# A change to a kernel

A Trainium2 kernel in raw Bass. Each change is traced through the code before it is run; then its result is given, and at the end why.

## The inputs

From the reference program:

~~~python
kernel_name = 'mk_gnn_ffn_d2_gnn_r32_637e79'
~~~

The reference program's inputs, by name, type and shape:

~~~text
x: float32 [3125, 256]
src: int32 [53125]
dst: int32 [53125]
L0_gnn_W: float32 [256, 256]
L0_gnn_att_src: float32 [4, 64]
L0_gnn_att_dst: float32 [4, 64]
L0_gnn_bias: float32 [256]
L0_ffn_W_gat: float32 [256, 16]
L0_ffn_att_src: float32 [4, 4]
L0_ffn_att_dst: float32 [4, 4]
L0_ffn_b_gat: float32 [16]
L0_ffn_ln_gamma: float32 [16]
L0_ffn_ln_beta: float32 [16]
L0_ffn_W1: float32 [4, 256, 512]
L0_ffn_b1: float32 [4, 512]
L0_ffn_W2: float32 [4, 512, 256]
L0_ffn_b2: float32 [4, 256]
L0_ffn_edge_index: int32 [2, 32768]
L1_gnn_W_in: float32 [256, 256]
L1_gnn_b_in: float32 [256]
L1_gnn_W_agg: float32 [3, 256, 256]
L1_gnn_W_self: float32 [3, 256, 256]
L1_gnn_b_hid: float32 [3, 256]
L1_gnn_W_out: float32 [256, 256]
L1_gnn_b_out: float32 [256]
L1_ffn_router_w: float32 [8, 256]
L1_ffn_w1: float32 [8, 256, 256]
L1_ffn_b1: float32 [8, 256]
L1_ffn_w2: float32 [8, 256, 256]
L1_ffn_b2: float32 [8, 256]
~~~

## The kernel

This version passes the check below. Parts that the changes do not touch are left out, as marked.

~~~python
import numpy as np
import concourse.bass as bass
from concourse import mybir
from contextlib import ExitStack, contextmanager
FP32 = mybir.dt.float32
F32R = mybir.dt.float32r
I32 = mybir.dt.int32
ALU = mybir.AluOpType
ACT = mybir.ActivationFunctionType
AX = mybir.AxisListType.X
RMAX = bass.bass_isa.ReduceOp.max
N, D = 3125, 256
P, T = 125, 25
G, J = 5, 5
HEADS = 4
E1 = 53125
C1 = 416
Q = 4
B1 = C1 // Q
C1P = C1 + 2 * Q
E2 = 32768
C2 = E2 // 128
B2 = C2 // Q
C2P = C2 + 2 * Q
PAD = N
CW = 450
NG = 7
CC = CW * NG
CELLS = (N + 1) * CC
ROWS = N + 1
KQ = 5
MSG = 260
TAB = 264
TRASH_MARK = 1024.0
NOW = 2
LATER = (Q - NOW) * B1
BESIDE = 3
BEFORE = LATER - BESIDE * B2
EXACT = 4096
HALF = CC // 2
MERGES = 2 * T
class Chain:
    def __init__(self, eng, sem):
        self.eng, self.sem, self.base, self.k = eng, sem, 0, 0
    def __call__(self, ins):
        ins.then_inc(self.sem, 1)
        self.k += 1
        self.eng.wait_ge(self.sem, self.base + self.k)
    @contextmanager
    def loop(self, turns, per):
        base, k = self.base, self.k
        with self.eng.Fori(0, turns) as i:
            self.base, self.k = base + (i * per + k), 0
            yield i
            assert self.k == per, (self.k, per)
        self.base, self.k = base, k + turns * per
def build_model(nc, x, src, dst, gat_W, gat_as, gat_ad, gat_b, rt_W, rt_as, rt_ad, rt_b, rt_gamma, rt_beta,
                f0_W1, f0_b1, f0_W2, f0_b2, rt_edges, gn_Win, gn_bin, gn_Wagg, gn_Wself, gn_bhid, gn_Wout,
                gn_bout, f1_router, f1_W1, f1_b1, f1_W2, f1_b2, out):
    ctx = ExitStack()
    with ctx:
        def sb(name, shape, dt=FP32):
            return ctx.enter_context(nc.sbuf_tensor(name, shape, dt))
        def shared(name, shape, later):
            def aligned(n):
                return -(-n // 32) * 32
            sizes = [aligned(4 * int(np.prod(sh[1:]))) for _, sh, _ in later]
            size = max(aligned(4 * int(np.prod(shape[1:]))), sum(sizes))
            with nc.sbuf_tensor(name, [shape[0], size // 4], FP32) as first:
                pass
            views = [sb(n, sh, dt) for n, sh, dt in later]
            if size > sum(sizes):
                sb(name + "_rest", [shape[0], (size - sum(sizes)) // 4])
            return [first] + views
        def sem(name):
            return ctx.enter_context(nc.semaphore(name))
        counts = [nc.dram_tensor(f"counts{k}", [CELLS + 128, 1], FP32).ap() for k in range(2)]
        sums = [nc.dram_tensor(f"sums{k}", [ROWS + 128, MSG], FP32).ap() for k in range(2)]
        tab_src = nc.dram_tensor("tab_src", [ROWS, TAB], FP32).ap()
        rt_src = nc.dram_tensor("rt_src", [N, 24], FP32).ap()
        X = sb("X", [P, T, D])
        BIG1, Z_hi = shared("BIG1", [128, T * TAB], [("Z_hi", [P, T, D], F32R)])
        BIG2, *piece = shared("BIG2", [128, KQ * KQ * CW], [(f"piece{k}", [P, KQ, CW], F32R) for k in range(KQ)])
        XT = sb("XT", [128, 2, CC])
        FW, Z_lo, Wagg = shared("FW", [128, 8192], [("Z_lo", [P, T, D], F32R), ("Wagg", [128, 3, 2, D], FP32)])
        RD = sb("RD", [128, CC])
# ... lines 87 to 100 left out
        bin_T = sb("bin_T", [128, 2])
        bhid_T = sb("bhid_T", [128, 3, 2])
        ident = sb("ident", [128, 128])
        ones = sb("ones", [128, 128])
        lower = sb("lower", [128, 128])
        dupw = sb("dupw", [128, 128])
        tie = sb("tie", [128, 8, 8])
        iota_i = sb("iota_i", [128, P], I32)
        iota_f = sb("iota_f", [128, P])
        pidx_i = sb("pidx_i", [128, 3], I32)
        pidx_f = sb("pidx_f", [128, 3])
        lane = pidx_f[:, 2:3]
        flag = sb("flag", [128, 8], I32)
        stats = sb("stats", [P, T, 6])
        ln = sb("ln", [P, 8, T])
        small = sb("small", [P, 10, T, HEADS])
        amax = sb("amax", [P, 2, HEADS])
        s16 = sb("s16", [P, 3, T, 16])
        tab2 = sb("tab2", [P, T, 24])
# ... lines 120 to 124 left out
        def column(k, dt=FP32):
            first = k * C1P if k < 7 else CC + (k - 7) * C1P
            part = xt_flat[:, first:first + C1P]
            return part if dt == FP32 else part.bitcast(dt)
        e_src, e_dst = column(0, I32), column(1, I32)
        src_f, dst_f, key_f, off_row, off_cell, dst_p, dst_t, div_f = (column(k) for k in range(2, 10))
# ... lines 131 to 134 left out
        hrow = BIG1[0:P, 0:T * D].rearrange("p (t h c) -> p t h c", h=HEADS, c=64)
        def carve(big, at, shape):
            size = int(np.prod(shape))
            names = "abcd"[:len(shape)]
            view = big[:, at:at + size].rearrange(
                f"p ({' '.join(names)}) -> p {' '.join(names)}", **dict(zip(names, shape)))
            return view, at + size
        at = 0
        gath, at = carve(BIG2, at, [2, Q, TAB])
        same, at = carve(BIG2, at, [2, Q, 128])
        msg, at = carve(BIG2, at, [2, Q, MSG])
        msum, at = carve(BIG2, at, [2, Q, MSG])
        samek, at = carve(BIG2, at, [Q, 128])
        diag, at = carve(BIG2, at, [3, Q, 128])
        owner, at = carve(BIG2, at, [Q, 128])
        picked, at = carve(BIG2, at, [Q, T, 8])
        onet, at = carve(BIG2, at, [2, Q, T])
        scr = picked.rearrange("p q t c -> p (q t c)")[:, 0:Q * 128].rearrange("p (q n) -> p q n", q=Q)
        assert at <= KQ * KQ * CW
        slot_i = sb("slot_i", [128, 2, 3, Q], I32)
        slot_f = sb("slot_f", [128, 2, 6, Q])
        late_i = sb("late_i", [128, 2, BESIDE], I32)
        late_f = sb("late_f", [128, 2, BESIDE])
        wgt = sb("wgt", [128, 2, Q, HEADS])
        uve = sb("uve", [128, Q, 8])
        sums_sb = BIG2[0:P, 0:T * MSG].rearrange("p (t h c) -> p t h c", h=HEADS, c=65)
        sums1_sb = FW[0:P, 0:T * MSG]
        kept, _ = carve(FW, T * MSG, [2, 2 * (B1 + 1)])
        at = 0
        gath2, at = carve(BIG1, at, [2, Q, 24])
        onep, at = carve(BIG1, at, [2, Q, P])
        msg2, at = carve(BIG1, at, [Q, 20])
        spread, at = carve(BIG1, at, [2, Q, T, 20])
        pd, at = carve(BIG1, at, [C2P])
        td, at = carve(BIG1, at, [C2P])
        dd, at = carve(BIG1, at, [C2P])
        halves, at = carve(BIG1, at, [C2P])
# ... lines 172 to 175 left out
        hh, at = carve(BIG2, 0, [2, 4, J * P])
# ... lines 177 to 180 left out
        bank = [ctx.enter_context(nc.psum_tensor(f"bank{k}", [128, 512], FP32)) for k in range(8)]
# ... lines 182 to 194 left out
        consts2 = sem("consts2")
# ... lines 196 to 201 left out
        S = [{k: sem(f"{k}_{i}") for k in ("xn", "tr", "xT", "h", "hev")} for i in range(4)]
# ... lines 203 to 205 left out
        f_out = sem("f_out")
        tab_rdy = sem("tab_rdy")
        tab_st = sem("tab_st")
        gidx = sem("gidx")
        gat_s = [sem(f"gathered{s}") for s in range(2)]
        diag_rdy = sem("diag_rdy")
        bc_rdy = sem("bc_rdy")
        prep = sem("prep")
        compared = sem("compared")
        msg_rdy = sem("msg_rdy")
        agg_rdy = sem("agg_rdy")
        msum_rdy = sem("msum_rdy")
        row_sc = [sem(f"row_sc{k}") for k in range(2)]
        cell_sc = [sem(f"cell_sc{k}") for k in range(2)]
        own_rdy = sem("own_rdy")
        pick_mm = sem("pick_mm")
        pick_done = sem("pick_done")
        diag2_rdy = sem("diag2_rdy")
        bc2_rdy = sem("bc2_rdy")
        own2_rdy = sem("own2_rdy")
        pick2_mm = sem("pick2_mm")
        pick2_done = sem("pick2_done")
        mg_ld = [sem(f"mg_ld{k}") for k in range(2)]
        mg_st = [sem(f"mg_st{k}") for k in range(2)]
        mg_sum = sem("mg_sum")
# ... lines 231 to 246 left out
        EX = [{k: sem(f"{k}_e{i}") for k in ("up", "act", "dn", "acc")} for i in range(2)]
# ... lines 248 to 270 left out
        COUNTED = [16 * (1 + NOW * B1 + LATER // 2), 16 * (1 + LATER // 2)]
        LD_GN = 16 * (3 + 3)
# ... lines 273 to 275 left out
        def free(n, j):
            return n + (2 if j == 0 else 1)
        @block.sync
        def _(sp):
# ... lines 280 to 290 left out
            for k in range(2):
                sv = sums[k][0:N, :].rearrange("(p t) c -> p (t c)", t=T)
                for a in range(0, T * MSG, CC):
                    b = min(a + CC, T * MSG)
                    sp.dma_start(sv[:, a:b], zrow[0:P, 0:b - a]).then_inc(z_sums, 16)
                sp.dma_start(sums[k][N:N + 129, :].rearrange("(a b) c -> a (b c)", b=3), zrow[0:43, 0:3 * MSG]).then_inc(z_sums, 16)
            sp.dma_start(tab_src[N:N + 1, :], zrow[0:1, 0:TAB]).then_inc(z_sums, 16)
            def clear_rest(k):
                sp.dma_start(counts[k][N * CC:N * CC + CC + 128, 0].rearrange("(o n) -> o n", n=149), zrow[0:22, 0:149]).then_inc(z_counts[k], 16)
# ... lines 300 to 319 left out
            halves_of = counts[1][0:N * CC, 0].rearrange("(p m n) -> p m n", m=2 * T, n=HALF)
            with sp.Fori(0, 2 * T) as i:
                sp.wait_ge(prep, i * 2 + 1)
                sp.dma_start(halves_of[:, bass.ds(i, 1), :].rearrange("p o n -> p (o n)"), zrow[0:P, 0:HALF]).then_inc(z_counts[1], 16)
            clear_rest(1)
            for k in range(2):
                sp.wait_ge(row_sc[k], 16 * (2 * B1 + k))
            for s in range(2):
                sp.wait_ge(gat_s[s], 64 * (B1 // 2 + 1))
            sp.wait_ge(prep, B1 + 1)
            sp.wait_ge(pick_mm, B1 + 1)
            for k, to in enumerate((BIG2[0:P, 0:T * MSG], sums1_sb)):
                sp.dma_start(to.rearrange("p (t c) -> p t c", c=MSG), sums[k][0:N, :].rearrange("(p t) c -> p t c", t=T)).then_inc(ld_sums, 16)
            sp.wait_ge(rt_tab_rdy, 1)
            sp.dma_start(rt_src.rearrange("(p t) c -> p t c", t=T), tab2[:, :, :]).then_inc(rt_tab_st, 16)
            cells = counts[0][0:N * CC, 0].rearrange("(p k n) -> p k n", k=T, n=CC)
            def stream(q, g):
                for k in range(KQ):
                    if k < KQ - 1:
                        sp.wait_ge(pc_free, q * (KQ - 1) + (k + 1))
                    else:
                        sp.wait_ge(ag_mm, q + 1)
                    sp.dma_start(piece[k][:, :, :].bitcast(FP32), cells[:, KQ * k:KQ * k + KQ, bass.ds(g * CW, CW)]).then_inc(pc_ld[k], 16)
            sp.wait_ge(rt_agg, 2)
            for k in range(2):
# ... lines 345 to 356 left out
            with sp.Fori(0, G) as g:
                def fetch(i):
                    sp.wait_ge(mg_st[i % 2], g * (8 * per) + 16 * (i // 2 + 1))
                    sp.sem_inc(sp_steps, 1)
                    sp.wait_ge(mg_row, g * per + (i + 1))
                    for a, c in ((merge_a, 0), (merge_b, 1)):
                        sp.dma_start(a[i % 2], parts[c][:, bass.ds(g * per + i, 1), :].rearrange("p o n -> p (o n)")).then_inc(mg_ld[i % 2], 16)
                def put(i):
                    sp.wait_ge(mg_sum, g * per + (i + 1))
                    sp.dma_start(parts[0][:, bass.ds(g * per + i, 1), :].rearrange("p o n -> p (o n)"), merge_a[i % 2]).then_inc(mg_st[i % 2], 16)
                fetch(0)
                for i in range(1, per):
# ... lines 369 to 383 left out
            with sp.Fori(0, 3) as l:
                sp.wait_ge(gn_mm, l * NG + 1)
                sp.dma_start(Wself[:, :, :], gn_Wself[bass.ds(l, 1), :, :].rearrange("o (k p) n -> p (o k) n", p=128)).then_inc(ld_wself, 16)
                with sp.Fori(0, NG) as g:
                    stream(l * NG + g, g)
# ... lines 389 to 399 left out
        def _(pool):
# ... lines 401 to 414 left out
            pool.affine_select(out=tie[:, :, :], in_=tie[:, :, :], compare_op=ALU.is_gt, fill=0.0, base=0,
                               pattern=[[1, 8], [-1, 8]], channel_multiplier=0).then_inc(consts, 1)
            pool.iota(iota_i[:, :], pattern=[[1, P]], base=0, channel_multiplier=0).then_inc(consts, 1)
            pool.iota(pidx_i[:, 0:1], pattern=[[0, 1]], base=ROWS, channel_multiplier=1).then_inc(consts, 1)
            pool.iota(pidx_i[:, 1:2], pattern=[[0, 1]], base=CELLS, channel_multiplier=1).then_inc(consts, 1)
            pool.iota(pidx_i[:, 2:3], pattern=[[0, 1]], base=0, channel_multiplier=1).then_inc(consts, 1)
            pool.wait_ge(mx, 1)
            pool.partition_all_reduce(amax[:, 1, :], amax[:, 0, :], P, RMAX).then_inc(mxr, 1)
            def gather(s, j, table, buf, done):
                pool.indirect_dma_start(
                    out=buf[:, s, j, :], out_offset=None, in_=table,
                    in_offset=bass.IndirectOffsetOnAxis(ap=slot_i[:, s, 0, j:j + 1], axis=0)).then_inc(done[s], 16)
            first = (tab_src, gath, gat_s)
            pool.wait_ge(tab_st, 16)
# ... lines 429 to 433 left out
            pool.wait_ge(z_counts[0], 16 * (T + 1))
            def ahead(k, rows, cells):
                if rows:
                    pool.dma_start(sums[k][ROWS:ROWS + 1, :], zrow[0:1, 0:MSG]).then_inc(row_sc[k], 16)
                if cells:
                    pool.dma_start(counts[k][CELLS:CELLS + 128, 0].rearrange("(o n) -> o n", o=1), zrow[0:1, 0:128]).then_inc(cell_sc[k], 16)
            def count(k, cell, number):
                pool.indirect_dma_start(
                    out=counts[k], out_offset=bass.IndirectOffsetOnAxis(ap=cell, axis=0),
                    in_=number, in_offset=None, compute_op=ALU.add).then_inc(cell_sc[k], 16)
            pool.sem_inc(sc_done, 1)
            ahead(0, False, True)
            ahead(1, True, False)
            with pool.Fori(0, B1 // 2) as it:
                for s in range(2):
                    b = it * 2 + s
                    pool.wait_ge(gidx, b + 3)
                    pool.wait_ge(prep, b + 1)
                    pool.wait_ge(msum_rdy, b + 3)
                    pool.wait_ge(cell_sc[0], b * 32 + 16)
                    pool.sem_inc(pool_steps, 1)
                    for j in range(Q):
                        pool.indirect_dma_start(
                            out=sums[j % 2], out_offset=bass.IndirectOffsetOnAxis(ap=slot_i[:, s, 1, j:j + 1], axis=0),
                            in_=msum[:, s, j, :], in_offset=None, compute_op=ALU.add).then_inc(row_sc[j % 2], 16)
                        if j % 2 == 0:
                            count(0, slot_i[:, s, 2, j // 2:j // 2 + 1], slot_f[:, s, 0, j // 2:j // 2 + 1])
                        gather(s, j, *first)
                        pool.wait_ge(row_sc[(j + 1) % 2], b * 32 + 16 * (j // 2 + 1))
                        if j == 1:
                            pool.wait_ge(cell_sc[0], b * 32 + 32)
                        pool.sem_inc(pool_steps, 1)
                        if j == 0:
                            pool.sem_inc(sc_done, 1)
            for s in range(2):
                pool.wait_ge(gat_s[s], 64 * (B1 // 2 + 1))
            pool.wait_ge(z_counts[1], 16 * (2 * T + 1))
            ahead(1, False, True)
            pool.wait_ge(prep, B1 + 1)
            late_base = [16 * (1 + NOW * B1), 16]
            def fetch_late(s, m, n, turn):
                pool.tensor_copy(late_i[:, s, 0:n], kept[:, 0, bass.ds(m, n)])
                pool.tensor_copy(late_f[:, s, 0:n], kept[:, 1, bass.ds(m, n)]).then_inc(late_idx, 1)
                pool.wait_ge(late_idx, turn + 1)
                pool.sem_inc(pool_steps, 1)
            def count_late(s, i, k, earlier):
                pool.wait_ge(cell_sc[k], earlier * 16 + late_base[k])
                pool.sem_inc(pool_steps, 1)
                count(k, late_i[:, s, i:i + 1], late_f[:, s, i:i + 1])
# ... lines 483 to 516 left out
        def _(pe):
            mm = pe.matmul
            pe.wait_ge(consts, 13)
            def tiles(i, product=None, done=None):
                s = S[i]
                pe.sem_inc(s["tr"], 5)
                if product:
                    pe.sem_inc(s["h"], 2)
                with pe.Fori(0, G) as g:
                    def turn(j):
                        n = g * J + j
                        pe.wait_ge(s["xn"], n + 1)
                        pe.wait_ge(s["xT"], free(n, j))
                        for k in range(2):
                            last = pe.transpose(bank[j % 2][:, k * P:(k + 1) * P], xn_s[:, j, k * 128:(k + 1) * 128], ident[0:P, 0:P])
                        last.then_inc(s["tr"], 1)
                    def multiply(j):
                        n = g * J + j
                        pe.wait_ge(s["xT"], n + 3)
                        pe.wait_ge(s["hev"], free(n, j))
                        product(j).then_inc(s["h"], 1)
                    for j in range(J):
                        turn(j)
                        if product and j:
                            multiply(j - 1)
                    if product:
                        multiply(J - 1)
            def with_weights(w, width):
                def product(j):
                    for k in range(2):
                        last = mm(bank[2 + j % 2][0:P, 0:width], xT_s[:, j % 2, k, :], w[:, k, :], start=k == 0, stop=k == 1)
                    return last
                return product
            pe.wait_ge(ld_gat, 64)
            tiles(0, with_weights(Wg, D))
            def spread_numbers(banks):
                for k, bk in banks:
                    last = mm(bank[bk][:, :], ones[:, :], diag[:, k, :, :].rearrange("p q n -> p (q n)"), start=True, stop=True)
                return last
            def pick(b0):
                for j in range(Q):
                    last = mm(bank[b0 + j // 2][:, (j % 2) * T * 8:(j % 2 + 1) * T * 8], owner[0:P, j, :],
                              uv[:, :, :].rearrange("p t c -> p (t c)"), start=True, stop=True)
                return last
            rows = ((0, 0), (1, 1), (2, 6))
            pe.wait_ge(diag_rdy, 1)
            spread_numbers(rows).then_inc(bc_rdy, 1)
            pe.wait_ge(own_rdy, 1)
            pe.wait_ge(compared, 1)
            pick(6).then_inc(pick_mm, 1)
            with pe.Fori(0, B1 // 2) as it:
                for s in range(2):
                    b = it * 2 + s
                    pe.wait_ge(diag_rdy, b + 2)
                    pe.wait_ge(compared, b + 1)
                    pe.wait_ge(pick_done, b + 1)
                    spread_numbers(rows).then_inc(bc_rdy, 1)
                    pe.wait_ge(msg_rdy, b + 1)
                    pe.wait_ge(msum_rdy, b + 2)
                    for j in range(Q):
                        last = mm(bank[2 + j][:, 0:MSG], same[:, s, j, :], msg[:, s, j, :], start=True, stop=True)
                    last.then_inc(agg_rdy, 1)
                    pe.wait_ge(own_rdy, b + 2)
                    pick(6).then_inc(pick_mm, 1)
            pe.wait_ge(ld_rt, 128)
            tiles(1, with_weights(W16, 16))
            for_router = bank[0]
            zero_l, zero_r = RD[:, 0:P], RD[:, 0:T * 20]
            pe.sem_inc(spread_used, 2)
            pe.wait_ge(rt_tab_rdy, 1)
            mm(for_router[0:P, 0:T * 20], zero_l, zero_r, start=True, stop=False, skip_group_check=True).then_inc(rt_agg, 1)
            rows2 = ((0, 1),)
            pe.wait_ge(diag2_rdy, 1)
            spread_numbers(rows2).then_inc(bc2_rdy, 1)
            pe.wait_ge(own2_rdy, 1)
            pick(2).then_inc(pick2_mm, 1)
            pe.wait_ge(diag2_rdy, 2)
            spread_numbers(rows2).then_inc(bc2_rdy, 1)
            with pe.Fori(0, B2 // 2) as it:
                for s in range(2):
                    b = it * 2 + s
                    pe.wait_ge(diag2_rdy, b + 3)
                    pe.wait_ge(own2_rdy, b + 2)
                    spread_numbers(rows2).then_inc(bc2_rdy, 1)
                    pe.wait_ge(pick2_done, b + 1)
                    pick(2).then_inc(pick2_mm, 1)
                    pe.wait_ge(spread_rdy, b + 1)
                    for j in range(Q):
# ... lines 605 to 611 left out
                    def up(e):
                        for m in range(n_m):
                            c = e * n_m + m
                            a = 2 * (c % 2)
                            pe.wait_ge(s["act"], g * (n_e * n_m) + (c + 1))
                            for lo, width, bk in ((0, 3 * P, a), (3 * P, 2 * P, a + 1)):
                                for k in range(2):
                                    last = mm(bank[bk][:, 0:width], w1[:, e, k, m * 128:(m + 1) * 128],
                                              XT[:, k, bass.ds(g * (J * P) + lo, width)], start=k == 0, stop=k == 1)
                            last.then_inc(s["up"], 1)
                    def down(e):
                        pe.wait_ge(s["act"], g * (n_e * n_m) + ((e + 1) * n_m + 2))
                        for j in range(J):
                            c = e * J + j
                            pe.wait_ge(s["acc"], g * (n_e * J) + (c + 1))
                            for m in range(n_m):
                                last = mm(bank[4 + c % 2][0:P, 0:D], hh[:, e % 2, m, j * P:(j + 1) * P], w2[:, e, m, :],
                                          start=m == 0, stop=m == n_m - 1)
                            last.then_inc(s["dn"], 1)
# ... lines 631 to 642 left out
            with pe.Fori(0, NG) as g:
                pe.wait_ge(deg_ev, g + 1)
                mm(bank[7][:, 0:CW], ones[0:P, :], RD[0:P, bass.ds(g * CW, CW)], start=True, stop=True).then_inc(deg_mm, 1)
            pe.wait_ge(ld_gn, LD_GN)
            pe.wait_ge(ld_win, 16)
# ... lines 648 to 656 left out
            def tile_cols(k, t):
                return XT[:, k, 0:N].rearrange("p (a t) -> p t a", t=T)[:, t, :]
            pe.wait_ge(rd_done, 1)
            largest = pe.value_load(flag[0:1, 0:1])
            with pe.Fori(0, 3) as l:
# ... lines 662 to 670 left out
                with pe.Fori(0, NG) as g:
                    q = l * NG + g
                    def aggregate(dt):
                        for k in range(KQ):
                            pe.wait_ge(pc_ld[k], q * 16 + 16)
                            for r in range(KQ):
                                t = KQ * k + r
                                for f in range(2):
                                    for z in (Z_hi, Z_lo):
                                        last = mm(bank[4 + f][:, 0:CW], z[:, t, f * 128:(f + 1) * 128].bitcast(dt), piece[k][:, r, :].bitcast(dt),
                                                  start=t == 0 and z is Z_hi, stop=t == T - 1 and z is Z_lo)
                            last.then_inc(pc_free if k < KQ - 1 else ag_mm, 1)
                    pe.wait_ge(ag_read, q + 1)
                    pe.sem_inc(pe_steps, 1)
# ... lines 685 to 706 left out
        def _(act):
            step = Chain(act, act_chain)
            fn = act.activation
            def root(i):
                act.wait_ge(ln_var, i + 1)
                fn(ln[:, 3, :], ln[:, 2, :], ACT.Sqrt).then_inc(ln_std, 1)
            def tiles(i, wide=None, store=None):
                s = S[i]
                act.sem_inc(s["xT"], 2)
                if store:
                    act.sem_inc(s["hev"], 2)
                with act.Fori(0, G) as g:
                    def copy(j):
                        n = g * J + j
                        act.wait_ge(s["tr"], n + 6)
                        if store:
                            act.wait_ge(s["h"], free(n, j))
                        got = bank[j % 2][:, 0:2 * P].rearrange("p (k n) -> p k n", k=2)
                        if wide:
                            last = fn(wide(n), got, ACT.Copy)
                        if store:
                            last = fn(xT_s[:, j % 2, :, :], got, ACT.Copy)
                        last.then_inc(s["xT"], 1)
                    def take(j):
                        n = g * J + j
                        act.wait_ge(s["h"], n + 3)
                        store(j, n).then_inc(s["hev"], 1)
                    for j in range(J):
                        copy(j)
                        if store and j:
                            take(j - 1)
                    if store:
                        take(J - 1)
            root(0)
            tiles(0, store=lambda j, n: fn(tab_h[:, n, :, 0:64], bank[2 + j % 2][0:P, 0:D].rearrange("p (h c) -> p h c", h=HEADS), ACT.Copy))
            def factors():
                for k, scale in ((4, 0.8), (5, 0.2), (6, 0.8), (7, -0.8)):
                    source = small[:, 2 if k < 6 else 3 if k == 6 else 8, :, :]
                    last = fn(small[:, k, :, :], source, ACT.Exp, scale=scale)
                last.then_inc(f_out, 1)
            act.wait_ge(f_in, 1)
            factors()
            act.sem_inc(msum_rdy, 2)
            def diagonals(b, numbers, ready):
                for k, a in enumerate(numbers):
                    for j in range(Q):
                        last = fn(diag[:, k, j, :], ident[:, :], ACT.Copy, scale=a[:, bass.ds(b * Q + j, 1)] if not isinstance(b, int) else a[:, b * Q + j:b * Q + j + 1])
                last.then_inc(ready, 1)
            act.wait_ge(idx_dve, 1)
            act.wait_ge(consts, 13)
            numbers1 = (dst_f, key_f, dst_p)
            diagonals(0, numbers1, diag_rdy)
            with act.Fori(0, B1 // 2) as it:
                for s in range(2):
                    b = it * 2 + s
                    act.wait_ge(bc_rdy, b + 1)
                    diagonals(b + 1, numbers1, diag_rdy)
                    act.wait_ge(agg_rdy, b + 1)
                    act.wait_ge(sc_done, b + 1)
                    for j in range(Q):
                        last = fn(msum[:, s, j, :], bank[2 + j][:, 0:MSG], ACT.Copy)
                    last.then_inc(msum_rdy, 1)
            root(1)
            tmajor = XT[:, :, 0:N].rearrange("p k (t n) -> p k t n", n=P)
            tiles(1, wide=lambda n: tmajor[:, :, n, :],
                  store=lambda j, n: fn(s16[:, 0, n, :], bank[2 + j % 2][0:P, 0:16], ACT.Copy))
            act.wait_ge(f_in, 2)
            factors()
            act.wait_ge(rt_tab_rdy, 1)
            diagonals(0, (pd,), diag2_rdy)
            act.wait_ge(bc2_rdy, 1)
            diagonals(1, (pd,), diag2_rdy)
# ... lines 779 to 782 left out
            act.wait_ge(ln_var, 3)
            fn(ln[:, 3, :], ln[:, 2, :], ACT.Sqrt).then_inc(ln_std, 1)
            act.wait_ge(f_in, 3)
            fn(small[:, 1, :, :], small[:, 1, :, :], ACT.Exp).then_inc(f_out, 1)
            def experts(i, n_e, n_m):
                s = EX[i]
# ... lines 789 to 816 left out
            with act.Fori(0, 3) as l:
                for t in range(T):
                    act.wait_ge(z_mm, l * T + (t + 1))
                    fn(Z_hi[:, t, :], bank[t % 2][0:P, 0:D], ACT.Copy).then_inc(z_hi, 1)
                with act.Fori(0, NG) as g:
                    act.wait_ge(gn_sum, l * NG + g + 2)
# ... lines 823 to 828 left out
            act.wait_ge(f_in, 4)
            fn(gates[:, :, :], gates[:, :, :], ACT.Exp).then_inc(f_out, 1)
            act.wait_ge(ld_f1, LD_F1)
            experts(1, 8, 2)
        @block.vector
        def _(dve):
            step = Chain(dve, dve_chain)
            tt, ts, stt = dve.tensor_tensor, dve.tensor_scalar, dve.scalar_tensor_tensor
            def cast(shape, a, axis):
                return a.unsqueeze(axis).to_broadcast(shape)
            dve.wait_ge(consts, 13)
            dve.tensor_copy(iota_f[:, :], iota_i[:, :])
            step(dve.tensor_copy(pidx_f[:, :], pidx_i[:, :]))
            ts(dupw[:, :], lower[:, :], TRASH_MARK, 1.0, ALU.mult, ALU.add).then_inc(consts2, 1)
            dve.wait_ge(ld_edges, 64)
            dve.tensor_copy(src_f, e_src)
            step(dve.tensor_copy(dst_f, e_dst))
            step(stt(key_f, dst_f, float(CC), src_f, ALU.mult, ALU.add))
            ts(off_row, dst_f, -1.0, pidx_f[:, 0:1], ALU.mult, ALU.add)
            step(ts(off_cell, key_f, -1.0, pidx_f[:, 1:2], ALU.mult, ALU.add))
            def divide(n, p, t, tmp, whole):
                step(ts(tmp, n, 0.5, 1.0 / T, ALU.add, ALU.mult))
                step(ts(tmp, tmp, -0.5, None, ALU.add))
                step(dve.tensor_copy(whole, tmp))
                step(dve.tensor_copy(p, whole))
                step(stt(t, p, -float(T), n, ALU.mult, ALU.add))
                step(ts(tmp, t, float(T), None, ALU.is_ge))
                step(tt(p, p, tmp, ALU.add))
                step(stt(t, tmp, -float(T), t, ALU.mult, ALU.add))
# ... lines 858 to 874 left out
            def rsqrt(i):
                dve.wait_ge(ln_std, i + 1)
                step(dve.reciprocal(ln[:, 4, :], ln[:, 3, :]))
                step(tt(ln[:, 4, :], ln[:, 4, :], ln[:, 2, :], ALU.mult))
                step(tt(ln[:, 4, :], ln[:, 4, :], ln[:, 3, :], ALU.add))
                step(dve.reciprocal(ln[:, 4, :], ln[:, 4, :]))
                step(ts(ln[:, 5, :], ln[:, 4, :], 2.0, None, ALU.mult))
            def normalised(i, g):
                for j in range(J):
                    n = g * J + j
                    dve.wait_ge(S[i]["tr"], n + 1)
                    ts(xn_s[:, j, :], X[:, n, :], ln[:, 0, bass.ds(n, 1)], ln[:, 5, bass.ds(n, 1)],
                       ALU.subtract, ALU.mult).then_inc(S[i]["xn"], 1)
            def heads(k):
                return small[:, k, :, :]
            def factors(turn):
                dve.tensor_reduce(amax[:, 0, :], heads(0).rearrange("p t h -> p h t"), AX, ALU.max).then_inc(mx, 1)
                dve.wait_ge(mxr, turn)
                top = cast([P, T, HEADS], amax[:, 1, :], 1)
                tt(heads(2), heads(0), top, ALU.subtract)
                step(tt(heads(3), heads(1), top, ALU.add))
                step(ts(heads(8), heads(3), 0.0, None, ALU.max))
                ts(heads(3), heads(3), 0.0, None, ALU.min).then_inc(f_in, 1)
                dve.wait_ge(f_out, turn)
                dve.tensor_copy(uv[:, :, 0:4], heads(6))
# ... lines 900 to 917 left out
            dve.wait_ge(S[0]["hev"], T + 2)
            dve.tensor_copy(tab[:, :, MSG:TAB], heads(4))
            dve.tensor_copy(tab_h[:, :, :, 64], heads(5))
            part = tab_h[:, :, :, 0:64]
            step(tt(part, part, cast([P, T, HEADS, 64], heads(5), 3), ALU.mult))
            dve.sem_inc(tab_rdy, 1)
            def numbers(s, b, e, ready):
                cols = bass.ds(b * Q, Q) if not isinstance(b, int) else slice(b * Q, b * Q + Q)
                dve.tensor_copy(slot_i[:, s, 0, :], e[:, cols]).then_inc(ready, 1)
            def owners(b, bk, t, ready, s):
                cols = bass.ds(b * Q, Q) if not isinstance(b, int) else slice(b * Q, b * Q + Q)
                ts(owner[0:P, :, :], bank[bk][0:P, :].rearrange("p (q n) -> p q n", q=Q), lane[0:P, 0:1], None, ALU.is_equal).then_inc(ready, 1)
                return tt(onet[:, s, :, :], cast([128, Q, T], iota_f[:, 0:T], 1), cast([128, Q, T], t[:, cols], 2), ALU.is_equal)
            def pick(b0, done, s):
                for h in range(2):
                    last = tt(picked[:, 2 * h:2 * h + 2, :, :], bank[b0 + h][:, 0:2 * T * 8].rearrange("p (q t c) -> p q t c", q=2, t=T),
                              cast([128, 2, T, 8], onet[:, s, 2 * h:2 * h + 2, :], 3), ALU.mult)
                step(last)
                dve.sem_inc(done, 1)
                step(dve.tensor_reduce(uve[:, :, :], picked.rearrange("p q t c -> p q c t"), AX, ALU.add))
            def weights(s, factors):
                step(tt(wgt[:, s, :, :], factors, uve[:, :, 0:4], ALU.mult))
                step(tt(wgt[:, s, :, :], wgt[:, s, :, :], uve[:, :, 4:8], ALU.max))
            def prepare(s, b):
                cols = bass.ds(b * Q, Q) if not isinstance(b, int) else slice(b * Q, b * Q + Q)
                shape = [128, Q, 128]
                f = lambda k: slot_f[:, s, k, :]
                owners(b, 6, dst_t, own_rdy, s)
                tt(same[:, s, :, :], bank[0][:, :].rearrange("p (q n) -> p q n", q=Q), cast(shape, dst_f[:, cols], 2), ALU.is_equal)
                step(tt(samek, bank[1][:, :].rearrange("p (q n) -> p q n", q=Q), cast(shape, key_f[:, cols], 2), ALU.is_equal))
                dve.sem_inc(compared, 1)
                tt(scr, same[:, s, :, :], cast(shape, lower[:, :], 1), ALU.mult)
                step(tt(samek, samek, cast(shape, dupw[:, :], 1), ALU.mult))
                dve.tensor_reduce(f(1), scr, AX, ALU.add)
                step(dve.tensor_reduce(f(4), samek, AX, ALU.add))
                stt(f(2), f(1), 0.0, off_row[:, cols], ALU.is_gt, ALU.mult)
                step(stt(f(3), f(4), TRASH_MARK, off_cell[:, cols], ALU.is_ge, ALU.mult))
            def post(s, b):
                f = lambda k: slot_f[:, s, k, :]
                dve.wait_ge(sc_done, b + 1)
                dve.tensor_copy(f(0)[:, 0:NOW], f(4)[:, 0:NOW])
                dve.tensor_copy(kept[:, 1, bass.ds(b * NOW, NOW)], f(4)[:, NOW:Q])
                tt(kept[:, 0, bass.ds(b * NOW, NOW)], f(3)[:, NOW:Q], key_f[:, bass.ds(b * Q + NOW, NOW)], ALU.add)
                tt(slot_i[:, s, 1, :], f(2), dst_f[:, bass.ds(b * Q, Q)], ALU.add)
                tt(slot_i[:, s, 2, 0:NOW], f(3)[:, 0:NOW], key_f[:, bass.ds(b * Q, NOW)], ALU.add).then_inc(prep, 1)
            numbers(0, 0, e_src, gidx)
            numbers(1, 1, e_src, gidx)
            dve.wait_ge(bc_rdy, 1)
            dve.wait_ge(consts2, 1)
            prepare(0, 0)
            with step.loop(B1 // 2, 16) as it:
                for s in range(2):
                    b = it * 2 + s
                    dve.wait_ge(pick_mm, b + 1)
                    pick(6, pick_done, s)
                    dve.wait_ge(gat_s[s], it * 64 + 64)
                    numbers(s, b + 2, e_src, gidx)
                    weights(s, gath[:, s, :, MSG:TAB])
                    dve.wait_ge(msum_rdy, b + 1)
                    tt(msg[:, s, :, :].rearrange("p q (h c) -> p q h c", c=65),
                       gath[:, s, :, 0:MSG].rearrange("p q (h c) -> p q h c", c=65),
                       cast([128, Q, HEADS, 65], wgt[:, s, :, :], 3), ALU.mult).then_inc(msg_rdy, 1)
                    post(s, b)
                    dve.wait_ge(bc_rdy, b + 2)
                    prepare(1 - s, b + 1)
            dve.sem_inc(prep, 1)
            dve.wait_ge(ld_sums, 32)
            dve.wait_ge(tab_st, 16)
            tot = BIG2[0:P, 0:T * MSG]
            step(tt(tab_h, tab_h, cast([P, T, HEADS, 65], heads(9), 3), ALU.mult))
            step(tt(tot, tot, sums1_sb, ALU.add))
            step(tt(sums_sb, sums_sb, tab_h, ALU.add))
            step(ts(heads(4), sums_sb[:, :, :, 64], 1e-30, None, ALU.max))
            step(dve.reciprocal(heads(5), heads(4)))
            step(tt(hrow, sums_sb[:, :, :, 0:64], cast([P, T, HEADS, 64], heads(5), 3), ALU.mult))
            step(tt(hid1, hid1, cast([P, T, D], row_b[:, :], 1), ALU.add))
            flat = lambda a: a.rearrange("p t c -> p (t c)")
            step(stt(flat(X[:, :, :]), flat(hid1), 0.0, flat(X[:, :, :]), ALU.max, ALU.add))
            dve.sem_inc(sums_free, 1)
            norm_stats(1)
# ... lines 998 to 1051 left out
            step(dve.tensor_reduce(ln[:, 1, :], sq, AX, ALU.add))
            ts(ln[:, 2, :], ln[:, 1, :], 1.0 / 16, 1e-5, ALU.mult, ALU.add).then_inc(ln_var, 1)
            rsqrt(2)
            step(tt(dev, dev, cast([P, T, 16], ln[:, 5, :], 2), ALU.mult))
# ... lines 1056 to 1081 left out
            def experts(i, n_e):
# ... lines 1083 to 1087 left out
                with step.loop(G, 0) as g:
                    for e in range(n_e):
                        for j in range(J):
# ... lines 1091 to 1093 left out
                            if e:
                                dve.wait_ge(s["acc"], g * (n_e * J) + (c - J + 3))
                            stt(X[:, n, :], bank[4 + c % 2][0:P, 0:D], gates[:, n, e:e + 1], X[:, n, :], ALU.mult, ALU.add).then_inc(s["acc"], 1)
                dve.wait_ge(s["acc"], G * n_e * J + 2)
            dve.wait_ge(ld_f0, LD_F0)
# ... lines 1099 to 1166 left out
_INS = ["x", "src", "dst", "L0_gnn_W", "L0_gnn_att_src", "L0_gnn_att_dst", "L0_gnn_bias", "L0_ffn_W_gat",
# ... lines 1168 to 1171 left out
def kernel(**inputs):
# ... lines 1173 to 1178 left out
    for name in _INS:
# ... lines 1180 to 1184 left out
        args.append(nc.dram_tensor(f"in_{name}", a.shape, _mybir.dt.from_np(a.dtype), kind="ExternalInput").ap())
    out = nc.dram_tensor("out_0", (N, D), _mybir.dt.float32, kind="ExternalOutput").ap()
# ... lines 1187 to 1190 left out
~~~

## The check

Each version is built for the chip and then run in the instruction-level simulator with its race detector on. The run must end, and the outputs must be finite and agree with the reference within bounds. A version can fail by a data race, a semaphore race, a deadlock, NaN or inf, wrong values, a read of memory that it has not written, or a refusal by the build. The simulator fills memory that was never written with NaN and refuses most reads of bytes that still belong to an earlier tile.

## Change 1, to the kernel above

~~~diff
--- before.py
+++ after.py
@@ -43,9 +43,13 @@
     def __init__(self, eng, sem):
         self.eng, self.sem, self.base, self.k = eng, sem, 0, 0
     def __call__(self, ins):
+        self.need(self.mark(ins))
+    def mark(self, ins):
         ins.then_inc(self.sem, 1)
         self.k += 1
-        self.eng.wait_ge(self.sem, self.base + self.k)
+        return self.k
+    def need(self, k):
+        self.eng.wait_ge(self.sem, self.base + k)
     @contextmanager
     def loop(self, turns, per):
         base, k = self.base, self.k
@@ -107,6 +111,7 @@
         tie = sb("tie", [128, 8, 8])
         iota_i = sb("iota_i", [128, P], I32)
         iota_f = sb("iota_f", [128, P])
+        middle = sb("middle", [128, 8])
         pidx_i = sb("pidx_i", [128, 3], I32)
         pidx_f = sb("pidx_f", [128, 3])
         lane = pidx_f[:, 2:3]
@@ -145,11 +150,12 @@
         msg, at = carve(BIG2, at, [2, Q, MSG])
         msum, at = carve(BIG2, at, [2, Q, MSG])
         samek, at = carve(BIG2, at, [Q, 128])
-        diag, at = carve(BIG2, at, [3, Q, 128])
+        diag, at = carve(BIG2, at, [2, Q, 128])
         owner, at = carve(BIG2, at, [Q, 128])
         picked, at = carve(BIG2, at, [Q, T, 8])
         onet, at = carve(BIG2, at, [2, Q, T])
-        scr = picked.rearrange("p q t c -> p (q t c)")[:, 0:Q * 128].rearrange("p (q n) -> p q n", q=Q)
+        scr, _ = carve(FW, 0, [Q, 128])
+        far, _ = carve(FW, Q * 128, [Q, 128])
         assert at <= KQ * KQ * CW
         slot_i = sb("slot_i", [128, 2, 3, Q], I32)
         slot_f = sb("slot_f", [128, 2, 6, Q])
@@ -212,12 +218,14 @@
         bc_rdy = sem("bc_rdy")
         prep = sem("prep")
         compared = sem("compared")
+        edges_done = sem("edges_done")
         msg_rdy = sem("msg_rdy")
         agg_rdy = sem("agg_rdy")
         msum_rdy = sem("msum_rdy")
         row_sc = [sem(f"row_sc{k}") for k in range(2)]
         cell_sc = [sem(f"cell_sc{k}") for k in range(2)]
         own_rdy = sem("own_rdy")
+        far_rdy = sem("far_rdy")
         pick_mm = sem("pick_mm")
         pick_done = sem("pick_done")
         diag2_rdy = sem("diag2_rdy")
@@ -326,7 +334,7 @@
                 sp.wait_ge(row_sc[k], 16 * (2 * B1 + k))
             for s in range(2):
                 sp.wait_ge(gat_s[s], 64 * (B1 // 2 + 1))
-            sp.wait_ge(prep, B1 + 1)
+            sp.wait_ge(edges_done, 1)
             sp.wait_ge(pick_mm, B1 + 1)
             for k, to in enumerate((BIG2[0:P, 0:T * MSG], sums1_sb)):
                 sp.dma_start(to.rearrange("p (t c) -> p t c", c=MSG), sums[k][0:N, :].rearrange("(p t) c -> p t c", t=T)).then_inc(ld_sums, 16)
@@ -469,7 +477,7 @@
                 pool.wait_ge(gat_s[s], 64 * (B1 // 2 + 1))
             pool.wait_ge(z_counts[1], 16 * (2 * T + 1))
             ahead(1, False, True)
-            pool.wait_ge(prep, B1 + 1)
+            pool.wait_ge(edges_done, 1)
             late_base = [16 * (1 + NOW * B1), 16]
             def fetch_late(s, m, n, turn):
                 pool.tensor_copy(late_i[:, s, 0:n], kept[:, 0, bass.ds(m, n)])
@@ -558,26 +566,31 @@
                     last = mm(bank[b0 + j // 2][:, (j % 2) * T * 8:(j % 2 + 1) * T * 8], owner[0:P, j, :],
                               uv[:, :, :].rearrange("p t c -> p (t c)"), start=True, stop=True)
                 return last
-            rows = ((0, 0), (1, 1), (2, 6))
+            rows = ((0, 0), (1, 1))
+            pe.sem_inc(agg_rdy, 1)
             pe.wait_ge(diag_rdy, 1)
             spread_numbers(rows).then_inc(bc_rdy, 1)
             pe.wait_ge(own_rdy, 1)
+            pick(6).then_inc(pick_mm, 1)
+            pe.wait_ge(diag_rdy, 2)
             pe.wait_ge(compared, 1)
-            pick(6).then_inc(pick_mm, 1)
+            pe.wait_ge(far_rdy, 1)
+            spread_numbers(rows).then_inc(bc_rdy, 1)
             with pe.Fori(0, B1 // 2) as it:
                 for s in range(2):
                     b = it * 2 + s
-                    pe.wait_ge(diag_rdy, b + 2)
-                    pe.wait_ge(compared, b + 1)
+                    pe.wait_ge(diag_rdy, b + 3)
+                    pe.wait_ge(compared, b + 2)
+                    pe.wait_ge(far_rdy, b + 2)
+                    spread_numbers(rows).then_inc(bc_rdy, 1)
+                    pe.wait_ge(own_rdy, b + 2)
                     pe.wait_ge(pick_done, b + 1)
-                    spread_numbers(rows).then_inc(bc_rdy, 1)
+                    pick(6).then_inc(pick_mm, 1)
                     pe.wait_ge(msg_rdy, b + 1)
                     pe.wait_ge(msum_rdy, b + 2)
                     for j in range(Q):
                         last = mm(bank[2 + j][:, 0:MSG], same[:, s, j, :], msg[:, s, j, :], start=True, stop=True)
                     last.then_inc(agg_rdy, 1)
-                    pe.wait_ge(own_rdy, b + 2)
-                    pick(6).then_inc(pick_mm, 1)
             pe.wait_ge(ld_rt, 128)
             tiles(1, with_weights(W16, 16))
             for_router = bank[0]
@@ -754,14 +767,26 @@
                 last.then_inc(ready, 1)
             act.wait_ge(idx_dve, 1)
             act.wait_ge(consts, 13)
-            numbers1 = (dst_f, key_f, dst_p)
+            act.wait_ge(consts2, 1)
+            numbers1 = (dst_f, key_f)
+            def distances():
+                fn(far[0:P, :, :].rearrange("p q n -> p (q n)"), bank[0][0:P, :], ACT.Abs, bias=middle[0:P, 0:1]).then_inc(far_rdy, 1)
             diagonals(0, numbers1, diag_rdy)
+            act.wait_ge(bc_rdy, 1)
+            distances()
+            diagonals(1, numbers1, diag_rdy)
+            act.wait_ge(bc_rdy, 2)
+            act.wait_ge(own_rdy, 1)
+            distances()
             with act.Fori(0, B1 // 2) as it:
                 for s in range(2):
                     b = it * 2 + s
-                    act.wait_ge(bc_rdy, b + 1)
-                    diagonals(b + 1, numbers1, diag_rdy)
-                    act.wait_ge(agg_rdy, b + 1)
+                    act.wait_ge(bc_rdy, b + 2)
+                    diagonals(b + 2, numbers1, diag_rdy)
+                    act.wait_ge(bc_rdy, b + 3)
+                    act.wait_ge(own_rdy, b + 2)
+                    distances()
+                    act.wait_ge(agg_rdy, b + 2)
                     act.wait_ge(sc_done, b + 1)
                     for j in range(Q):
                         last = fn(msum[:, s, j, :], bank[2 + j][:, 0:MSG], ACT.Copy)
@@ -839,6 +864,7 @@
             dve.wait_ge(consts, 13)
             dve.tensor_copy(iota_f[:, :], iota_i[:, :])
             step(dve.tensor_copy(pidx_f[:, :], pidx_i[:, :]))
+            ts(middle[:, 0:1], lane, -float(T), -float(T // 2), ALU.mult, ALU.add)
             ts(dupw[:, :], lower[:, :], TRASH_MARK, 1.0, ALU.mult, ALU.add).then_inc(consts2, 1)
             dve.wait_ge(ld_edges, 64)
             dve.tensor_copy(src_f, e_src)
@@ -928,30 +954,41 @@
                 cols = bass.ds(b * Q, Q) if not isinstance(b, int) else slice(b * Q, b * Q + Q)
                 ts(owner[0:P, :, :], bank[bk][0:P, :].rearrange("p (q n) -> p q n", q=Q), lane[0:P, 0:1], None, ALU.is_equal).then_inc(ready, 1)
                 return tt(onet[:, s, :, :], cast([128, Q, T], iota_f[:, 0:T], 1), cast([128, Q, T], t[:, cols], 2), ALU.is_equal)
-            def pick(b0, done, s):
+            def pick_product(b0, s):
                 for h in range(2):
                     last = tt(picked[:, 2 * h:2 * h + 2, :, :], bank[b0 + h][:, 0:2 * T * 8].rearrange("p (q t c) -> p q t c", q=2, t=T),
                               cast([128, 2, T, 8], onet[:, s, 2 * h:2 * h + 2, :], 3), ALU.mult)
-                step(last)
+                return step.mark(last)
+            def pick_sum():
+                return step.mark(dve.tensor_reduce(uve[:, :, :], picked.rearrange("p q t c -> p q c t"), AX, ALU.add))
+            def pick(b0, done, s):
+                step.need(pick_product(b0, s))
                 dve.sem_inc(done, 1)
-                step(dve.tensor_reduce(uve[:, :, :], picked.rearrange("p q t c -> p q c t"), AX, ALU.add))
+                step.need(pick_sum())
             def weights(s, factors):
                 step(tt(wgt[:, s, :, :], factors, uve[:, :, 0:4], ALU.mult))
                 step(tt(wgt[:, s, :, :], wgt[:, s, :, :], uve[:, :, 4:8], ALU.max))
-            def prepare(s, b):
-                cols = bass.ds(b * Q, Q) if not isinstance(b, int) else slice(b * Q, b * Q + Q)
-                shape = [128, Q, 128]
-                f = lambda k: slot_f[:, s, k, :]
-                owners(b, 6, dst_t, own_rdy, s)
-                tt(same[:, s, :, :], bank[0][:, :].rearrange("p (q n) -> p q n", q=Q), cast(shape, dst_f[:, cols], 2), ALU.is_equal)
-                step(tt(samek, bank[1][:, :].rearrange("p (q n) -> p q n", q=Q), cast(shape, key_f[:, cols], 2), ALU.is_equal))
-                dve.sem_inc(compared, 1)
-                tt(scr, same[:, s, :, :], cast(shape, lower[:, :], 1), ALU.mult)
-                step(tt(samek, samek, cast(shape, dupw[:, :], 1), ALU.mult))
-                dve.tensor_reduce(f(1), scr, AX, ALU.add)
-                step(dve.tensor_reduce(f(4), samek, AX, ALU.add))
-                stt(f(2), f(1), 0.0, off_row[:, cols], ALU.is_gt, ALU.mult)
-                step(stt(f(3), f(4), TRASH_MARK, off_cell[:, cols], ALU.is_ge, ALU.mult))
+            def columns(b):
+                return bass.ds(b * Q, Q) if not isinstance(b, int) else slice(b * Q, b * Q + Q)
+            shape1 = [128, Q, 128]
+            def compare_cells(b):
+                dve.wait_ge(bc_rdy, b + 1)
+                tt(samek, bank[1][:, :].rearrange("p (q n) -> p q n", q=Q), cast(shape1, key_f[:, columns(b)], 2), ALU.is_equal)
+            def compare_rows(s, b):
+                dve.wait_ge(far_rdy, b + 1)
+                return step.mark(tt(same[:, s, :, :], bank[0][:, :].rearrange("p (q n) -> p q n", q=Q), cast(shape1, dst_f[:, columns(b)], 2), ALU.is_equal))
+            def weigh(s):
+                tt(scr, same[:, s, :, :], cast(shape1, lower[:, :], 1), ALU.mult)
+                return step.mark(tt(samek, samek, cast(shape1, dupw[:, :], 1), ALU.mult))
+            def number(s):
+                dve.tensor_reduce(slot_f[:, s, 1, :], scr, AX, ALU.add)
+                return step.mark(dve.tensor_reduce(slot_f[:, s, 4, :], samek, AX, ALU.add))
+            def speak(s, b):
+                stt(slot_f[:, s, 2, :], slot_f[:, s, 1, :], 0.0, off_row[:, columns(b)], ALU.is_gt, ALU.mult)
+                return step.mark(stt(slot_f[:, s, 3, :], slot_f[:, s, 4, :], TRASH_MARK, off_cell[:, columns(b)], ALU.is_ge, ALU.mult))
+            def own(s, b):
+                ts(owner[0:P, :, :], far[0:P, :, :], float(T // 2) + 0.5, None, ALU.is_lt).then_inc(own_rdy, 1)
+                tt(onet[:, s, :, :], cast([128, Q, T], iota_f[:, 0:T], 1), cast([128, Q, T], dst_t[:, columns(b)], 2), ALU.is_equal)
             def post(s, b):
                 f = lambda k: slot_f[:, s, k, :]
                 dve.wait_ge(sc_done, b + 1)
@@ -962,25 +999,47 @@
                 tt(slot_i[:, s, 2, 0:NOW], f(3)[:, 0:NOW], key_f[:, bass.ds(b * Q, NOW)], ALU.add).then_inc(prep, 1)
             numbers(0, 0, e_src, gidx)
             numbers(1, 1, e_src, gidx)
-            dve.wait_ge(bc_rdy, 1)
             dve.wait_ge(consts2, 1)
-            prepare(0, 0)
+            compare_cells(0)
+            step.need(compare_rows(0, 0))
+            dve.sem_inc(compared, 1)
+            step.need(weigh(0))
+            step.need(number(0))
+            own(0, 0)
+            step.need(speak(0, 0))
             with step.loop(B1 // 2, 16) as it:
                 for s in range(2):
                     b = it * 2 + s
                     dve.wait_ge(pick_mm, b + 1)
-                    pick(6, pick_done, s)
+                    got = pick_product(6, s)
+                    compare_cells(b + 1)
+                    step.need(got)
+                    dve.sem_inc(pick_done, 1)
+                    got = pick_sum()
+                    dve.wait_ge(agg_rdy, b + 1)
+                    cmp = compare_rows(1 - s, b + 1)
+                    step.need(cmp)
+                    dve.sem_inc(compared, 1)
+                    cmp = weigh(1 - s)
+                    step.need(got)
                     dve.wait_ge(gat_s[s], it * 64 + 64)
                     numbers(s, b + 2, e_src, gidx)
-                    weights(s, gath[:, s, :, MSG:TAB])
+                    got = step.mark(tt(wgt[:, s, :, :], gath[:, s, :, MSG:TAB], uve[:, :, 0:4], ALU.mult))
+                    step.need(cmp)
+                    cmp = number(1 - s)
+                    step.need(got)
+                    got = step.mark(tt(wgt[:, s, :, :], wgt[:, s, :, :], uve[:, :, 4:8], ALU.max))
+                    own(1 - s, b + 1)
+                    step.need(got)
                     dve.wait_ge(msum_rdy, b + 1)
                     tt(msg[:, s, :, :].rearrange("p q (h c) -> p q h c", c=65),
                        gath[:, s, :, 0:MSG].rearrange("p q (h c) -> p q h c", c=65),
                        cast([128, Q, HEADS, 65], wgt[:, s, :, :], 3), ALU.mult).then_inc(msg_rdy, 1)
+                    step.need(cmp)
+                    cmp = speak(1 - s, b + 1)
                     post(s, b)
-                    dve.wait_ge(bc_rdy, b + 2)
-                    prepare(1 - s, b + 1)
-            dve.sem_inc(prep, 1)
+                    step.need(cmp)
+            dve.sem_inc(edges_done, 1)
             dve.wait_ge(ld_sums, 32)
             dve.wait_ge(tab_st, 16)
             tot = BIG2[0:P, 0:T * MSG]
~~~

### Trace

1. Hunks in order.
- `Chain` splits into `mark` and `need`.
- New SBUF tensor `middle`.
- `diag` shrinks to [2, Q, 128]; `scr` and new `far` are carved from `FW` 0:512 and 512:1024.
- New semaphores `edges_done`, `far_rdy`.
- SP and Pool wait on `edges_done` in place of `prep >= B1 + 1`.
- PE: `rows` loses bank 6, `agg_rdy` starts at 1, spreads run one batch further ahead, order becomes spread, pick, aggregate.
- ACT: `distances()` reads bank 0 into `far`; waits shift.
- DVE writes `middle`; `prepare` is split and interleaved with the pick.

2. Counts. B1 = 104, b = 0..103.
- Marks per b: `pick_product`, `pick_sum`, `compare_rows`, `weigh`, first `wgt`, `number`, second `wgt`, `speak` = 8, so 16 per trip, matching `step.loop(B1 // 2, 16)`. Every `need` uses a k from the same trip.
- `diag_rdy`, `bc_rdy`, `far_rdy` end at 106; PE's largest wait is `diag_rdy >= 106`, ACT's is `bc_rdy >= 106`.
- `compared`, `own_rdy`, `pick_mm`, `agg_rdy` end at 105; the largest waits are 105 each.
- `prep` now ends at 104; the SP clearing loop needs at most 49*2+1 = 99.
- `diagonals(105)` reads columns 420..423 of C1P = 424. `dst_f` and `key_f` are written over their whole column, so the range is in bounds and written.

3. Can the new order deadlock? Prologue: diag 1, bc 1, far 1, then DVE gives compared 1 and own 1; PE picks, ACT gave diag 2, PE spreads (bc 2), ACT writes far 2. Trip 0: DVE passes `pick_mm >= 1`, `bc_rdy >= 2`, `agg_rdy >= 1` (preset), `far_rdy >= 2`, gives compared 2, own 2, msg 1, prep 1. PE needs diag 3 (ACT after bc 2), compared 2, far 2: bc 3, pick 2, aggregate, agg 2. ACT passes bc 3, own 2, agg 2, `sc_done >= 1` (preset). Trip 1: DVE needs agg 2 and far 3, both produced without DVE trip 1. `post` needs `sc_done >= 2`, from Pool trip 0 after `msum_rdy >= 3`, from ACT trip 0. Trip 103 needs nothing above the totals of step 2. No cycle forms.

4. PSUM banks. The Trainium skill, "PSUM — Partial Sum Buffer", states that two engines on one bank and quadrant collide, reads included.
- Bank 0: `compare_rows(b+1)` follows `far_rdy >= b + 2`, the end of ACT's read of that spread. ACT's next read follows `bc_rdy >= b + 3`, a spread issued after `compared >= b + 2` and `far_rdy >= b + 2`. The last spread (batch 105) is read by ACT alone; `tiles(1)` transposes wait on `xn`, which follows `ld_sums`, `row_sc` and ACT's last `msum`.
- Bank 1: `compare_cells` precedes the marked `compare_rows`; DVE's queue is strict FIFO, and `compared` follows `step.need(cmp)`.
- Banks 6, 7: pick b+1 waits `pick_done >= b + 1`, given after `need(got)` on `pick_product`. The first pick lost `compared >= 1`, which protected bank 6 while the spread used it; it no longer does.

5. SBUF across engines.
- `far`: written after `own_rdy >= b + 2`, the increment on the `ts` that read the previous batch. Read by `own` after the `far_rdy` wait in `compare_rows`.
- `owner`: `own(b+1)` follows `pick_mm >= b + 1`; PE reads after `own_rdy >= b + 2`.
- `same[1-s]`: overwritten after `agg_rdy >= b + 1`, which with the preset is aggregate b-1, its last reader. PE's aggregate b reads `same[s]` after `compared >= b + 2`.
- `msg[s]`: `msum_rdy >= b + 1` means ACT copied b-2, so aggregate b-2 is finished.
- `diag`: `diagonals(b+2)` follows `bc_rdy >= b + 2`, the spread of b+1.
- `middle`: written just before the instruction that increments `consts2`; ACT waits `consts2 >= 1`. `lane` is written behind a `step`.
- SP loads into `BIG2` and `sums1_sb` (FW 0:6500, over `scr` and `far`) after `edges_done`, `pick_mm >= 105` and `row_sc`; ACT's last `far` write precedes its last `msum`, and `row_sc` depends on that. `kept` starts at 6500, clear of both. Earlier users of `FW`, if any, would be in left-out lines.

6. Same-engine order on DVE. The Trainium skill, "VectorE: DVE Perf Modes", warns that a read directly after a write on this engine is stale without a semaphore.
- `weigh` reads `same` and `samek` after `need(cmp)`; `number` follows `need` on `weigh`; `speak` follows `need` on `number`.
- `uve` is read after `need(got)` on `pick_sum`; `wgt` steps each have a `need`.
- `onet[1-s]` is read next trip, behind `need` on the later `speak`. `samek` is rewritten behind the same wait.
- `post(s, b)` reads rows 2, 3, 4 of `slot_f[s]`, written last trip and needed at its end. This trip's `number` and `speak` write slot 1-s; Pool reads only row 0.

7. The tail. Does `edges_done` order the last `kept` writes? The end of trip 103 is `cmp = speak(1 - s, b + 1)`, `post(s, b)`, `step.need(cmp)`, then `dve.sem_inc(edges_done, 1)`. The `need` covers `speak`, issued before `post`, so `post(1, 103)` has no completion wait before the increment. The PSUM page cited in step 4 states that a sequencer-side increment waits only for dispatch of earlier instructions. Before the change, `prepare`'s steps followed `post`.
Pool's own waits: in its loop `prep >= b + 1`, 104 at b = 103, which is the increment on the last instruction of `post(1, 103)`, after both `kept` writes. `fetch_late` comes later on Pool, so the reads are ordered through `prep`. SP's load over `BIG2` follows `row_sc`, raised by scatters issued after that same `prep` wait. The suspicion closes on `pool.wait_ge(prep, b + 1)`.

8. Values. `middle` = -25p - 12, `far` = |dst - 25p - 12|, and `< 12.5` holds for dst in 25p..25p+24, that is p = dst div 25. Pad dst = 3125 gives p = 125, outside 0:P, owner 0 everywhere. All numbers are small integers, exact in fp32 if `Abs` is exact there; the Trainium skill, "ScalarE: Activation LUTs", gives abs a 1 ULP budget and puts it in every set, and the margin is 0.5. PSUM input, SBUF bias pointer and output all start at partition 0, which is legal.

9. Weighing. No fault was found: counts agree, bank 0 is passed in turn between PE, ACT and DVE, and each deferred `need` precedes its reader. The riskiest new accesses are ACT's read of bank 0, closed by `dve.wait_ge(far_rdy, b + 1)` and `pe.wait_ge(far_rdy, b + 2)`, and the last `post` ahead of `edges_done`, closed by Pool's `prep` wait. The version should pass.

Verdict before the run: it passes the check (chance of passing: 72 in 100).

### Result

The version passed the check.

## Why change 1 passed

A near version failed with a semaphore race:

~~~text
SemaphoreRace: Pool (I-532) waits for semaphore $152 prep >= 104, which can be met by DVE (I-4107) (incremented it to 104) and also by DVE (I-4113) (incremented it to 105): on hardware the wait may pass after either.
~~~

From that version to this one:

~~~diff
--- before.py
+++ after.py
@@ -219,4 +219,5 @@
         prep = sem("prep")
         compared = sem("compared")
+        edges_done = sem("edges_done")
         msg_rdy = sem("msg_rdy")
         agg_rdy = sem("agg_rdy")
@@ -334,5 +335,5 @@
             for s in range(2):
                 sp.wait_ge(gat_s[s], 64 * (B1 // 2 + 1))
-            sp.wait_ge(prep, B1 + 1)
+            sp.wait_ge(edges_done, 1)
             sp.wait_ge(pick_mm, B1 + 1)
             for k, to in enumerate((BIG2[0:P, 0:T * MSG], sums1_sb)):
@@ -477,5 +478,5 @@
             pool.wait_ge(z_counts[1], 16 * (2 * T + 1))
             ahead(1, False, True)
-            pool.wait_ge(prep, B1 + 1)
+            pool.wait_ge(edges_done, 1)
             late_base = [16 * (1 + NOW * B1), 16]
             def fetch_late(s, m, n, turn):
@@ -1039,5 +1040,5 @@
                     post(s, b)
                     step.need(cmp)
-            dve.sem_inc(prep, 1)
+            dve.sem_inc(edges_done, 1)
             dve.wait_ge(ld_sums, 32)
             dve.wait_ge(tab_st, 16)
~~~

The weak place is the tail of the DVE edge loop: `cmp = speak(1 - s, b + 1)`, `post(s, b)`, `step.need(cmp)`, then a bare `sem_inc`. The `need` covers `speak` only, so nothing on DVE waits for the last `post` to complete before the increment.

The Trainium skill, "PSUM — Partial Sum Buffer", states that an increment on a sequencer instruction waits only for earlier instructions to be dispatched.

In the near version that increment was `dve.sem_inc(prep, 1)`. At b = 103, `pool.wait_ge(prep, b + 1)` asks for 104. From 103, either `post`'s `.then_inc(prep, 1)` (likely I-4107) or the bare increment (likely I-4113) reaches it. The message gives the rule: a wait that two unordered increments can meet is a race. Pool could then scatter before `slot_i` was written (not run).

The kernel before the change had the same bare increment. There `prepare`, ending in a `step`, stood between it and `post`.

`dve.sem_inc(edges_done, 1)` leaves `prep` with only `post`'s 104 increments. `edges_done` can still arrive early, which does no harm in the printed lines. Pool passes `prep >= 104` before `fetch_late` reads `kept`, and SP's loads also wait for `row_sc`, raised by scatters issued after that wait. The pass is the simulator's; the chip was not run.

The trace in hindsight. The forecast was right. Step 7 decided it: it saw that the closing increment is unordered with the last `post` and closed on Pool's `prep` wait, which holds because `prep` ends at 104 (step 2).

Step 4 names the wrong guard in "`compared >= 1`, which protected bank 6": the spread's reader there was the `ts` in `owners`, which raised `own_rdy`, and `pe.wait_ge(own_rdy, 1)` already guarded it, so `compared` was redundant for that bank.

Three points rested on left-out lines: step 2 (`e_dst` filled to column 423), step 4 (where `xn` is raised for `tiles(1)`) and step 5 (earlier users of `FW`). The pass settles these for the simulator. `Abs` on the chip was not run.

To carry over. When a change moves or defers the completion wait ahead of a bare `sem_inc`, check which engine instruction that wait still covers, and whether the semaphore also takes `then_inc` increments that another engine counts.
